# A change to a kernel

A Trainium2 kernel in raw Bass. Each change is traced through the code before it is run; then its result is given, and at the end why.

## The inputs

The reference program's inputs, by name, type and shape:

~~~text
x: float32 [128, 64, 128]
ctx_1024: float32 [128, 64, 128]
mask_BxSxS2_bf1: bool [128, 64, 64]
g_xattn: float32 [4]
g_ffn: float32 [4]
L0_xattn_Wq: float32 [128, 1024]
L0_xattn_Wk: float32 [128, 1024]
L0_xattn_Wv: float32 [128, 1024]
L0_xattn_Wo: float32 [1024, 128]
L0_ffn_W_sw: float32 [128, 8]
L0_ffn_b_sw: float32 [8]
L0_ffn_W1: float32 [8, 128, 512]
L0_ffn_b1: float32 [8, 512]
L0_ffn_W2: float32 [8, 512, 128]
L0_ffn_b2: float32 [8, 128]
L1_xattn_wq: float32 [128, 128]
L1_xattn_bq: float32 [128]
L1_xattn_wk: float32 [128, 128]
L1_xattn_bk: float32 [128]
L1_xattn_wv: float32 [128, 128]
L1_xattn_bv: float32 [128]
L1_xattn_wo: float32 [128, 128]
L1_xattn_bo: float32 [128]
L1_ffn_w1: float32 [512, 128]
L1_ffn_b1: float32 [512]
L1_ffn_w2: float32 [128, 512]
L1_ffn_b2: float32 [128]
L2_xattn_Wq: float32 [128, 128]
L2_xattn_bq: float32 [128]
L2_xattn_Wk: float32 [128, 128]
L2_xattn_bk: float32 [128]
L2_xattn_Wv: float32 [128, 128]
L2_xattn_bv: float32 [128]
L2_xattn_Wo: float32 [128, 128]
L2_xattn_bo: float32 [128]
L2_ffn_router_kernel_DE: float32 [128, 8]
L2_ffn_kernel_gating_EDF: float32 [8, 128, 256]
L2_ffn_kernel_up_EDF: float32 [8, 128, 256]
L2_ffn_kernel_down_EFD: float32 [8, 256, 128]
L3_xattn_Wq: float32 [128, 128]
L3_xattn_bq: float32 [128]
L3_xattn_Wk: float32 [128, 128]
L3_xattn_bk: float32 [128]
L3_xattn_Wv: float32 [128, 128]
L3_xattn_bv: float32 [128]
L3_xattn_Wo: float32 [128, 128]
L3_xattn_bo: float32 [128]
L3_ffn_Wg: float32 [128, 8]
L3_ffn_W1: float32 [8, 128, 512]
L3_ffn_b1: float32 [8, 512]
L3_ffn_W2: float32 [8, 512, 128]
L3_ffn_b2: float32 [8, 128]
~~~

## The kernel

This version passes the check below. Parts that the changes do not touch are left out, as marked.

~~~python
from contextlib import ExitStack
import numpy as np
import concourse.bass as bass
from concourse import mybir
P = 128
ALU = mybir.AluOpType
ACT = mybir.ActivationFunctionType
F32 = mybir.dt.float32
BF16 = mybir.dt.bfloat16
U8 = mybir.dt.uint8
I32 = mybir.dt.int32
U32 = mybir.dt.uint32
AX = mybir.AxisListType
BATCH, SEQ, D = 128, 64, 128
TOKENS = BATCH * SEQ
TILES = TOKENS // P
HEADS = 16
EXPERTS = 8
CAP = TOKENS // EXPERTS
FF = 512
FF2 = 256
SLOTS = 512
SUB = SLOTS // P
SLOT_TILES = TOKENS // SLOTS
REGION = TOKENS + SLOTS
TOP2_TILES = 2 * TOKENS // SLOTS + EXPERTS
PAD_ROWS = TOP2_TILES * SLOTS
BATCH_TILES = 8
LN_EPS = 1e-5
# ... lines 30 to 36 stand in the diff
    c[:, C_IDENT:C_IDENT + P] = np.eye(P)
    c[:, C_TRI:C_TRI + P] = np.triu(np.ones((P, P)))
    c[:, C_ONES:C_ONES + P] = 1.0
    for j in range(4):
        c[:, C_JMASK + j] = (np.arange(P) % 32) // 8 == j
# ... lines 42 to 48 stand in the diff
        self.counts = {}
    def live(self, s):
        return self.i is not None or 0 <= self.t - s < self.items
    def par(self, s, buffers=2):
        return (self.t - s) % buffers
    def item(self, s):
        return self.t - s if self.i is None else self.i * self.unroll + (self.t - s)
    def done(self, s):
        if self.i is None:
            return max(0, min(self.t - s + 1, self.items))
# ... lines 59 to 64 stand in the diff
        return self.eng.to_reg(self.i * (self.unroll // items) + (self.t - s + 1) // items)
    def landed(self, s, dmas=1):
        if self.i is None:
            return 16 * dmas * ((self.t - s) // 2 + 1) if self.t >= s else 0
        return self.eng.to_reg(self.i * (8 * dmas * self.unroll) + 16 * dmas * ((self.t - s) // 2 + 1))
def pipeline(eng, items, depth, emit, unroll=2):
    first = -(-depth // unroll) * unroll
    for t in range(first):
        emit(Step(eng, items, t))
    with eng.Fori(0, (items - first) // unroll) as i:
        for k in range(unroll):
            emit(Step(eng, items, first + k, i, unroll, depth))
    for t in range(items, items + depth - 1):
        emit(Step(eng, items, t))
def wait(eng, sem, count):
    if not (isinstance(count, int) and count <= 0):
        eng.wait_ge(sem, count)
class Phase:
    def __init__(self, nc, ctx, name):
        self.nc, self.ctx, self.name = nc, ctx, name
        self.held = []
        ctx.callback(self.clear)
    def clear(self):
        self.nc.clear_and_free_semaphores(self.held)
        self.nc.all_engine_barrier()
    def sb(self, name, shape, dt=F32):
        return self.ctx.enter_context(self.nc.sbuf_tensor(f"{self.name}_{name}", shape, dt))
    def ps(self, name, shape, dt=F32):
        return self.ctx.enter_context(self.nc.psum_tensor(f"{self.name}_{name}", shape, dt))
    def sem(self, name):
        self.held.append(self.nc.alloc_semaphore(f"{self.name}_{name}"))
        return self.held[-1]
    def sems(self, names):
        return [self.sem(n) for n in names.split()]
def load_inputs(nc, g, t):
    with ExitStack() as ctx:
        ph = Phase(nc, ctx, "setup")
        gates_raw = ph.sb("gates_raw", [P, 8])
        loaded, tanh_done, gates_in = ph.sems("loaded tanh_done gates_in")
        block = ctx.enter_context(nc.Block())
        @block.sync
        def _(sp):
            sp.dma_start(gates_raw[:, 0:4], t["g_xattn"].partition_broadcast(P)).then_inc(gates_in, 16)
            sp.dma_start(gates_raw[:, 4:8], t["g_ffn"].partition_broadcast(P)).then_inc(gates_in, 16)
            sp.dma_start(g.const[:, :], t["consts"]).then_inc(loaded, 16)
            sp.dma_start(g.x[:, :, :], t["x"].rearrange("(t p) d -> p t d", p=P)).then_inc(loaded, 16)
            sp.wait_ge(loaded, 32)
        @block.scalar
        def _(act):
            act.wait_ge(gates_in, 32)
            nc.scalar.activation(g.gate[:, :], gates_raw[:, :], ACT.Tanh).then_inc(tanh_done, 1)
        @block.vector
        def _(dve):
            nc.vector.memset(g.neg_half[:, :], -0.5).then_inc(tanh_done, 1)
            nc.vector.memset(g.eps[:, :], LN_EPS).then_inc(tanh_done, 1)
            dve.wait_ge(loaded, 32)
            nc.vector.tensor_copy(g.const_bf[:, :], g.const[:, 0:384]).then_inc(tanh_done, 1)
class Head:
    def __init__(self, ph, g, rows, ks, own):
        self.g, self.rows, self.ks, self.own = g, rows, ks, own
# ... lines 125 to 128 left out
        self.index_done, self.terms_done, self.combined = ph.sems("index_done terms_done combined")
        self.partly = [ph.sem(f"partly{k}") for k in range(ks + own - 1)]
    def gather(self, nc, pool, t, s, ready, count):
        g, n0, n2 = self.g, t.done(s), t.done(s + 2)
# ... lines 133 to 144 left out
    def combine(self, nc, pool, t, s, ready, count):
        g, n1, n2 = self.g, t.done(s), t.done(s + 1)
        landed = t.landed(s, 2 * self.ks)
        tiles = bass.ds(t.item(s) * 2, 2)
        xs = g.x[:, tiles, :]
# ... lines 150 to 168 left out
        self.g, self.w, self.bias, self.kind, self.slots, self.tiles = g, w, bias, kind, slots, tiles
# ... lines 170 to 173 left out
        self.st, self.mv = ph.sb("tail_st", [P, 2, tiles, 6]), ph.sb("tail_mv", [P, 2, tiles, 2])
        self.var_eps, self.rstd = ph.sb("tail_var_eps", [P, 2, tiles]), ph.sb("tail_rstd", [P, 2, tiles])
        self.prod = ph.sb("products", [P, tiles, EXPERTS, D])
        self.rev, self.base = ph.sb("rev", [P, EXPERTS]), ph.sb("slot_base", [P, EXPERTS])
        self.rest, self.cand = ph.sb("rest", wide), ph.sb("cand", wide)
        self.topv, self.best = ph.sb("topv", narrow), ph.sb("best", narrow)
        self.hot = [ph.sb(f"hot{k}", wide) for k in range(self.ks)]
        self.chosen, self.before, self.of_batch = ph.sb("chosen", wide, BF16), ph.sb("before", [P, EXPERTS], BF16), ph.sb("of_batch", [P, EXPERTS])
# ... lines 182 to 185 left out
        self.rows = ph.sb("rows_out", [P, 2, tiles, D])
# ... lines 187 to 193 left out
        self.ph, self.steps = ph, {}
# ... lines 195 to 220 left out
        g, par, k = self.g, t.par(s), self.tiles
        out = s + 5 + self.nb
        n0, n2, n3 = t.done(s), t.done(s + 2), t.done(s + 3)
# ... lines 224 to 274 left out
    def count(self, nc, pe, t, s, bank):
        tri, ones = self.g.const_bf[:, C_TRI:C_TRI + P], self.g.const_bf[:, C_ONES:C_ONES + P]
        chosen = self.chosen[:, :, :].rearrange("p t e -> p (t e)")
        n = BATCH_TILES * EXPERTS
        nc.tensor.matmul(bank[:, 0:n], tri, chosen, start=True, stop=False)
        for shift in range(EXPERTS, n, EXPERTS):
            nc.tensor.matmul(bank[:, shift:n], ones, chosen[:, 0:n - shift], start=False, stop=False)
        nc.tensor.matmul(bank[:, 0:n], ones, self.before[:, :].unsqueeze(1).broadcast_to([P, BATCH_TILES, EXPERTS]),
                         start=False, stop=True).then_inc(self.counted, 1)
    def read_counts(self, nc, dve, t, s, bank, neighbour=None):
# ... lines 285 to 293 left out
        g, k, V = self.g, self.tiles, nc.vector
        n0, n1, n3 = t.done(s), t.done(s + 1), t.done(s + 3)
# ... lines 296 to 396 left out
def attention_narrow(nc, g, name, gate_col, wq, bq, wk, bk, wv, bv, wo, bo, kind, mask=None, head=None, tail=None):
    ITEMS, TPI = TILES // 2, 2
    SCALE = float(1.0 / np.sqrt(np.float32(8)))
    folded = kind == "masked"
    with ExitStack() as ctx:
        ph = Phase(nc, ctx, name)
        head = head and Head(ph, g, *head)
        tail = tail and Tail(ph, g, *tail, 2)
        wq_s, wk_s, wv_s = ph.sb("wq", [P, D]), ph.sb("wk", [P, D]), ph.sb("wv", [P, 2, 64])
        wo_s = ph.sb("wo", [P, 2, 2, D]) if folded else ph.sb("wo", [P, D])
        bq_s, bk_s = ph.sb("bq", [P, 1]), ph.sb("bk", [P, 1])
        bv_s, bo_s = ph.sb("bv", [P, 64]), ph.sb("bo", [1, D])
        bq_scaled, bk_masked = ph.sb("bq_scaled", [P, 1]), ph.sb("bk_masked", [P, 4])
        ctx_t = ph.sb("ctx_t", [P, 2, 256])
        st, mv = ph.sb("st", [P, 2, TPI, 6]), ph.sb("mv", [P, 2, TPI, 2])
        var_eps, rstd = ph.sb("var_eps", [P, 2, TPI]), ph.sb("rstd", [P, 2, TPI])
        xn, xn_t = ph.sb("xn", [P, 2, TPI, D]), ph.sb("xn_t", [P, 2, 256])
        q_t, k_t = ph.sb("q_t", [P, 2, 256]), ph.sb("k_t", [P, 2, 4, 256])
        val = ph.sb("val", [P, 2, 4, 8, 18])
        prob = ph.sb("prob", [P, 2, 4, TPI, 4, 64])
        top = ph.sb("top", [P, 4, TPI, 4])
        prob_t = ph.sb("prob_t", [P, 16, P])
        recip = ph.sb("recip", [P, TPI, 8, 2])
# ... lines 420 to 423 left out
        S = ph.ps("S", [P, 4, TPI, 4, 64])
        PT = ph.ps("PT", [P, 2, 512])
        A, B = ph.ps("A", [P, 512]), ph.ps("B", [P, 512])
        weights_in, ready = ph.sem("weights_in"), ph.sem("ready")
        ctx_in = [ph.sem(f"ctx_in{k}") for k in range(2)]
# ... lines 429 to 436 left out
        block = ctx.enter_context(nc.Block())
        LOADED = 16 * (9 + (mask is not None) + folded)
        READY = 5 + (mask is not None)
        UNROLL = tail.nb if tail else 2
        DEPTH = 8
        ident = g.const[:, C_IDENT:C_IDENT + P]
# ... lines 443 to 463 left out
            def step(t):
                done_v = t.done(4)
                if t.live(2):
                    wait(sp, v_filled, done_v)
                    sp.dma_start(ctx_t[:, t.par(2), :], g.ctx_t[:, bass.ds(t.item(2) * 256, 256)]).then_inc(
                        ctx_in[t.par(2)], 16)
# ... lines 470 to 477 left out
        def _(pool):
            F = 2 if head else 0
# ... lines 480 to 677 left out
        def _(pe):
            def step(t):
# ... lines 680 to 731 left out
                if ranks_next:
# ... lines 733 to 735 left out
                    bank_read((v_drained, n5), (wo_drained if folded else ot_drained, n7), (counts_read, ranks_before))
                    tail.count(nc, pe, t, 8, A[:, 256:512])
                if t.live(4):
                    pe.wait_ge(ready, READY)
                    wait(pe, xt_drained, n2)
                    bank_read((v_drained, n5), (wo_drained if folded else ot_drained, n7))
# ... lines 742 to 747 left out
                if t.live(7) and not folded:
                    pe.wait_ge(ready, READY)
                    wait(pe, ot_drained, n7)
                    wait(pe, qk_drained, n3)
                    bank_read((o_drained, n6), (wo_drained, n8))
# ... lines 753 to 761 left out
                if t.live(6):
                    pe.wait_ge(ready, READY)
                    wait(pe, o_drained, n6)
                    wait(pe, v_drained, n4)
                    bank_read((xt_drained, n2), (wo_drained if folded else ot_drained, n7), (counts_read, ranks))
# ... lines 767 to 780 left out
                if t.live(5):
                    pe.wait_ge(ready, READY)
                    wait(pe, pt_drained[2], n5)
                    wait(pe, pt_drained[3], n5)
                    wait(pe, v_drained, n5)
                    if folded:
                        wait(pe, qk_drained, n3)
                    else:
                        wait(pe, wo_drained, n7)
                    bank_read((qk_drained, n3), (o_drained, n6))
                    for tile in range(2):
                        for b in range(2):
                            for hp in range(8):
                                col = 144 * tile + 18 * hp
                                last = nc.tensor.matmul(
                                    B[64 * b:64 * b + 64, col:col + 18],
                                    prob_t[:, 4 * (hp // 2) + 2 * tile + hp % 2, 64 * b:64 * b + 64],
# ... lines 798 to 803 stand in the diff
    with ExitStack() as ctx:
        ph = Phase(nc, ctx, "l0")
        tail = Tail(ph, g, *router, 1)
        wq_s, wk_s = ph.sb("wq", [P, 8, P]), ph.sb("wk", [P, 8, P])
        wv_s, wo_s = ph.sb("wv", [P, 2, 512]), ph.sb("wo", [P, 8, D])
        ctx_t = ph.sb("ctx_t", [P, 2, P])
        st, mv = ph.sb("st", [P, 2, 6]), ph.sb("mv", [P, 2, 2])
        var_eps, rstd = ph.sb("var_eps", [P, 2]), ph.sb("rstd", [P, 2])
        xn, xn_t = ph.sb("xn", [P, 2, D]), ph.sb("xn_t", [P, 2, P])
        q_t, k_t = ph.sb("q_t", [P, 2, 8, P]), ph.sb("k_t", [P, 2, 8, P])
        val = ph.sb("val", [P, 2, 2, 8, 64])
        prob = ph.sb("prob", [P, 2, 8, 2, 64])
        top, total, recip = ph.sb("top", [P, 2, 8]), ph.sb("total", [P, 2, 8, 2]), ph.sb("recip", [P, 8, 2])
        prob_t = ph.sb("prob_t", [P, 8, P])
        ctx_out, ctx_out_t = ph.sb("ctx_out", [P, 8, 2, 64]), ph.sb("ctx_out_t", [P, 8, P])
        S, O = ph.ps("S", [P, 2, 8, 64]), ph.ps("O", [P, 2, 8, 64])
# ... lines 820 to 823 left out
        weights_in, ready, zeroed, rows_zeroed, first_zeroed = ph.sems("weights_in ready zeroed rows_zeroed first_zeroed")
        UNROLL = tail.nb
        tail.slots_clear = (first_zeroed, 16 * DEPTH)
        ctx_in = [ph.sem(f"ctx_in{k}") for k in range(2)]
        (stats_part, stats_done, eps_done, rstd_done, xn_done, s_filled, s_drained, top_done, prob_ready,
         total_done, o_filled, recip_done, o_drained) = ph.sems(
            "stats_part stats_done eps_done rstd_done xn_done s_filled s_drained top_done prob_ready "
            "total_done o_filled recip_done o_drained")
        BANKS = [[("q0", 3), ("v0", 4), ("pt1", 5)], [("q1", 3), ("v1", 4), ("wo", 7)],
                 [("k0", 3), ("xt", 2), ("ot0", 6)], [("k1", 3), ("pt0", 5), ("ot1", 6)]]
        filled = {n: ph.sem(n + "_filled") for uses in BANKS for n, _ in uses}
        drained = {n: ph.sem(n + "_drained") for uses in BANKS for n, _ in uses}
        where = {n: b for b, uses in enumerate(BANKS) for n, _ in uses}
        ident = g.const[:, C_IDENT:C_IDENT + P]
        block = ctx.enter_context(nc.Block())
        @block.sync
        def _(sp):
            sp.dma_start(wq_s[:, :, :], t_in["L0_wq"].rearrange("d (c n) -> d c n", c=8)).then_inc(weights_in, 16)
            sp.dma_start(wk_s[:, :, :], t_in["L0_wk"].rearrange("d (c n) -> d c n", c=8)).then_inc(weights_in, 16)
            sp.dma_start(wv_s[:, :, :], t_in["L0_wv"]).then_inc(weights_in, 16)
            sp.dma_start(wo_s[:, :, :], t_in["L0_wo"].rearrange("(c p) d -> p c d", p=P)).then_inc(weights_in, 16)
            tail.load(sp)
            sp.wait_ge(zeroed, 1)
            def step(t):
                values = t.done(4)
                if t.live(2):
                    wait(sp, filled["v1"], values)
                    sp.dma_start(ctx_t[:, t.par(2), :], g.ctx_t[:, bass.ds(t.item(2) * P, P)]).then_inc(ctx_in[t.par(2)], 16)
                if t.i is None and t.t < DEPTH:
                    sp.dma_start(first_v[t.t], zeros[:, :]).then_inc(first_zeroed, 16)
                if t.live(0):
                    sp.dma_start(slots_v[bass.ds(t.item(0), 1)].rearrange("n p a -> (n p) a"), zeros[:, 0:slots_v.shape[2]]).then_inc(
                        rows_zeroed, 16)
            pipeline(sp, ITEMS, DEPTH, step)
            sp.wait_ge(rows_zeroed, 16 * ITEMS)
        @block.gpsimd
        def _(pool):
            def step(t):
                n0 = t.done(0)
                if t.live(0):
                    pool.wait_ge(ready, 1)
                    wait(pool, stats_done, n0)
                    nc.gpsimd.tensor_tensor(var_eps[:, t.par(0):t.par(0) + 1], mv[:, t.par(0), 1:2], g.eps[:, 0:1],
                                            ALU.add).then_inc(eps_done, 1)
                    pool.wait_ge(ready, 1)
                    wait(pool, eps_done, n0)
                    nc.gpsimd.tensor_tensor(rstd[:, t.par(0):t.par(0) + 1], var_eps[:, t.par(0):t.par(0) + 1],
                                            g.neg_half[:, 0:1], ALU.pow).then_inc(rstd_done, 1)
                tail.pool(nc, pool, t, 8)
            pipeline(pool, ITEMS, 8 + tail.depth(), step, UNROLL)
            tail.finish(pool, ITEMS)
        @block.vector
        def _(dve):
# ... lines 877 to 880 left out
            def step(t):
                n0, n1, n2, n3, n4, n5, n6, n7 = (t.done(s) for s in range(8))
# ... lines 883 to 923 left out
                    nc.vector.scalar_tensor_tensor(xs, R[:, where["wo"], 0:D].unsqueeze(1), g.gate[:, 0:1], xs,
                                                   ALU.mult, ALU.add).then_inc(drained["wo"], 1)
# ... lines 926 to 1067 left out
        ph = Phase(nc, ctx, name)
# ... lines 1069 to 1076 left out
        expert, row, used = ph.sb("expert", [P, TOP2_TILES]), ph.sb("row", [P, TOP2_TILES]), ph.sb("used", [P, TOP2_TILES])
        end_row = ph.sb("end_row", [P, E], I32)
        TOT = ph.ps("TOT", [P, E])
        shifted, soft_ready, diff_ready, diff_exp, chained, counted, ends_known, rows_zeroed = ph.sems(
            "shifted soft_ready diff_ready diff_exp chained counted ends_known rows_zeroed")
        block = ctx.enter_context(nc.Block())
        V = nc.vector
        @block.sync
        def _(sp):
            if ks == 2:
                sp.wait_ge(ends_known, 1)
                for e in range(E):
                    end = sp.value_load(end_row[0:1, e:e + 1], min_val=PAD_ROWS, max_val=PAD_ROWS + E * REGION - SLOTS)
                    sp.dma_start(g.slots[bass.ds(end, SLOTS)].rearrange("(p s) d -> p s d", s=SUB), zero_rows[:, :, :]).then_inc(
                        rows_zeroed, 16)
                sp.wait_ge(rows_zeroed, 16 * E)
# ... lines 1093 to 1174 left out
        def _(act):
            if kind == "first":
                return
            act.wait_ge(shifted, 1)
            nc.scalar.activation(soft[:, :, :], soft[:, :, :], ACT.Exp).then_inc(soft_ready, 1)
            if ks == 2:
                act.wait_ge(shifted, 2)
                nc.scalar.activation(second[:, :], second[:, :], ACT.Exp).then_inc(soft_ready, 1)
                act.wait_ge(diff_ready, 1)
                nc.scalar.activation(second[:, :], second[:, :], ACT.Exp).then_inc(diff_exp, 1)
        @block.tensor
        def _(pe):
            if ks == 2:
                ones = g.const_bf[:, C_ONES:C_ONES + P]
                nc.tensor.matmul(TOT[:, :], ones, g.total_by_row[:, :], start=True, stop=True).then_inc(counted, 1)
# ... lines 1190 to 1193 left out
        ph = Phase(nc, ctx, "combine")
# ... lines 1195 to 1197 left out
        block = ctx.enter_context(nc.Block())
# ... lines 1199 to 1202 left out
        def _(pool):
            for n in range(GROUPS):
                if n >= 4:
                    pool.wait_ge(term_done, n - 3)
                for tile in range(n * GROUP, n * GROUP + GROUP):
                    pool.indirect_dma_start(got[:, n % 4, tile % GROUP, :], None, rows,
                                            bass.IndirectOffsetOnAxis(ap=g.get[0][:, tile:tile + 1], axis=0),
                                            bounds_check=rows.shape[0] - 1, oob_is_err=False).then_inc(arrived[n % 4], 16)
        @block.vector
        def _(dve):
            for n in range(GROUPS):
                dve.wait_ge(arrived[n % 4], 16 * GROUP * (n // 4 + 1))
                if n >= 2:
                    dve.wait_ge(added, n - 1)
                nc.vector.tensor_tensor(term[:, n % 2, :, :], got[:, n % 4, :, :],
                                        g.weight[0][:, tiles(n)].unsqueeze(2).broadcast_to([P, GROUP, D]), ALU.mult).then_inc(term_done, 1)
                dve.wait_ge(term_done, n + 1)
                nc.vector.tensor_tensor(g.x[:, tiles(n), :], g.x[:, tiles(n), :], term[:, n % 2, :, :], ALU.add).then_inc(added, 1)
        @block.sync
        def _(sp):
            for n in range(GROUPS):
                sp.wait_ge(added, n + 1)
                sp.dma_start(out_v[:, tiles(n), :], g.x[:, tiles(n), :]).then_inc(stored, 16)
            sp.wait_ge(stored, 16 * GROUPS)
def experts(nc, g, name, slots, rows, w1, b1, w2, b2, kind):
    dynamic = kind == "silu"
    ITEMS = TOP2_TILES if dynamic else SLOT_TILES
    DEPTH = 5
    FC = 2 if dynamic else 4
    C = ERF_C if kind == "gelu" else 1.0
    with ExitStack() as ctx:
        ph = Phase(nc, ctx, name)
        xs = ph.sb("xs", [P, 2, SUB, D])
# ... lines 1236 to 1241 left out
        X, Y, H = ph.ps("X", [P, 512]), ph.ps("Y", [P, 512]), ph.ps("H", [P, 4, 512])
# ... lines 1243 to 1248 left out
        block = ctx.enter_context(nc.Block())
# ... lines 1250 to 1382 left out
def bitlinear_ffn(nc, g, t_in):
    ITEMS, DEPTH, UNROLL = TILES // 2, 11, 4
    gate_col = 5
    with ExitStack() as ctx:
        ph = Phase(nc, ctx, "bit")
# ... lines 1388 to 1393 left out
        st, mv = ph.sb("st", [P, 2, 2, 6]), ph.sb("mv", [P, 2, 2, 2])
        var_eps, rstd = ph.sb("var_eps", [P, 2, 2]), ph.sb("rstd", [P, 2, 2])
        xn, hid = ph.sb("xn", [P, 4, 2, D]), ph.sb("hid", [P, 4, 2, FF])
        ssq, big = ph.sb("ssq", [P, 2, 4, 2]), ph.sb("big", [P, 2, 4, 2])
        root, unit, inv = ph.sb("root", [P, 2, 2]), ph.sb("unit", [P, 2, 2]), ph.sb("inv", [P, 2, 2])
        mult, deq = ph.sb("mult", [P, 2, 4, 2]), ph.sb("deq", [P, 2, 4, 2])
# ... lines 1400 to 1404 left out
        XT, H = ph.ps("XT", [P, 1024], BF16), ph.ps("H", [P, 2, FF])
        HT, Y, W = ph.ps("HT", [P, 8, P], BF16), ph.ps("Y", [P, 512]), ph.ps("W", [P, 512])
# ... lines 1407 to 1412 left out
        block = ctx.enter_context(nc.Block())
        V = nc.vector
        @block.sync
        def _(sp):
            sp.dma_start(w_raw[0][:, :], t_in["B_w1"]).then_inc(weights_in, 16)
            sp.dma_start(w_raw[1][:, :].rearrange("p (c d) -> p c d", c=4), t_in["B_w2"].rearrange("(c p) d -> p c d", p=P)).then_inc(
                weights_in, 16)
            sp.dma_start(b1_s[:, :], t_in["B_b1"].partition_broadcast(P)).then_inc(weights_in, 16)
            sp.dma_start(b2_s[:, :], t_in["B_b2"].partition_broadcast(P)).then_inc(weights_in, 16)
# ... lines 1422 to 1556 left out
        def _(act):
            def step(t):
# ... lines 1559 to 1571 left out
                if t.live(3):
# ... lines 1573 to 1575 left out
                    for k in range(2):
                        last = nc.scalar.activation(x_round[:, k, :], xn[:, t.par(3, 4), k, :], ACT.Identity, bias=magic[:, :],
                                                    scale=mult[:, 0, t.par(3, 4), k:k + 1])
# ... lines 1579 to 1591 left out
                if t.live(8):
# ... lines 1593 to 1595 left out
                    for k in range(2):
                        last = nc.scalar.activation(h_round[:, k, :], hid[:, t.par(8, 4), k, :], ACT.Identity, bias=magic[:, :],
                                                    scale=mult[:, 1, t.par(8, 4), k:k + 1])
# ... lines 1599 to 1601 left out
        def _(pe):
            pe.wait_ge(w_summed, 1)
            nc.tensor.matmul(W[:, 0:2], g.const[:, C_ONES:C_ONES + P], w_sum[:, :], start=True, stop=True).then_inc(w_totalled, 1)
            ident = g.const_bf[:, C_IDENT:C_IDENT + P]
            def step(t):
                n4, n5, n6, n9, n10, n11 = (t.done(s) for s in (4, 5, 6, 9, 10, 11))
                if t.live(4):
                    pe.wait_ge(ready, 1)
                    wait(pe, xq_done, n4)
                    wait(pe, xt_drained, n5)
# ... lines 1612 to 1614 left out
                if t.live(5):
                    pe.wait_ge(ready, 1)
                    wait(pe, xt_drained, n5)
                    wait(pe, h_read, n6)
# ... lines 1619 to 1639 left out
def build(nc, t, out):
    with ExitStack() as ctx:
        g = G()
        g.x = ctx.enter_context(nc.sbuf_tensor("x_stream", [P, TILES, D], F32))
        g.const = ctx.enter_context(nc.sbuf_tensor("const_table", [P, C_COLS], F32))
        g.const_bf = ctx.enter_context(nc.sbuf_tensor("const_bf", [P, 384], BF16))
        g.gate = ctx.enter_context(nc.sbuf_tensor("gates", [P, 8], F32))
        g.neg_half = ctx.enter_context(nc.sbuf_tensor("neg_half", [P, 8], F32))
        g.eps = ctx.enter_context(nc.sbuf_tensor("eps", [P, 8], F32))
        g.ctx_t = t["ctx_t"]
        g.slots = nc.dram_tensor("slots", [PAD_ROWS + EXPERTS * REGION, D], F32).ap()
        load_inputs(nc, g, t)
        def sb(name, shape, dt=F32):
            return ctx.enter_context(nc.sbuf_tensor(name, shape, dt))
        g.xn, g.logits = sb("xn_all", [P, TILES, D]), sb("logits", [P, TILES, EXPERTS])
        g.get = [sb(f"get{k}", [P, TILES], U32) for k in range(2)]
        g.weight = [sb(f"weight{k}", [P, TILES]) for k in range(2)]
        g.put = [sb(f"put{k}", [P, TILES], U32) for k in range(2)]
        g.keep, g.put_row = sb("keep", [P, TILES]), [sb(f"put_row{k}", [P, TILES]) for k in range(2)]
        g.tile_expert, g.tile_row = sb("tile_expert", [P, TOP2_TILES], I32), sb("tile_row", [P, TOP2_TILES], I32)
        g.total_by_row = sb("total_by_row", [P, EXPERTS], BF16)
        def moe(n, slots, kind, act_kind, col):
            rows = nc.dram_tensor(f"rows{n}", [PAD_ROWS if kind == "top2" else TOKENS, D], F32).ap()
            weigh(nc, g, f"weigh{n}", kind, col)
            experts(nc, g, f"experts{n}", slots, rows, t[f"F{n}_w1"], t.get(f"F{n}_b1"), t[f"F{n}_w2"], t.get(f"F{n}_b2"), act_kind)
            return rows
# ... lines 1666 to 1673 stand in the diff
        rows2 = moe(2, g.slots, "top2", "silu", 6)
        attention_narrow(nc, g, "l3", 3, t["L3_wq"], t["L3_bq"], t["L3_wk"], t["L3_bk"], t["L3_wv"], t["L3_bv"],
                         t["L3_wo"], t["L3_bo"], "stable", head=(rows2, 2, False), tail=(t["F3_wg"], None, "gated", first_rows))
        rows3 = moe(3, first_rows, "gated", "relu", 7)
# ... lines 1678 to 1684 stand in the diff
        return r.transpose(0, 2, 1, 3).reshape(w.shape[0], 2, -1)
    for n, p, tr in (("L1", "L1_xattn_w", True), ("L2", "L2_xattn_W", False), ("L3", "L3_xattn_W", True)):
        for m in "qkvo":
            w = a[p + m]
# ... lines 1689 to 1695 stand in the diff
    o["F3_wg"], o["F2_wg"] = a["L3_ffn_Wg"].T, a["L2_ffn_router_kernel_DE"].T
    for n in (0, 3):
        for m in ("W1", "b1", "W2", "b2"):
            o[f"F{n}_{m.lower()}"] = a[f"L{n}_ffn_{m}"]
        o[f"F{n}_b1"] = o[f"F{n}_b1"].reshape(EXPERTS, 4, P).transpose(0, 2, 1)
    o["F2_w1"] = np.concatenate([a["L2_ffn_kernel_gating_EDF"], a["L2_ffn_kernel_up_EDF"]], axis=2)
    o["F2_w2"] = a["L2_ffn_kernel_down_EFD"]
    o["B_w1"], o["B_w2"] = a["L1_ffn_w1"].T, a["L1_ffn_w2"].T
    o["B_b1"], o["B_b2"] = a["L1_ffn_b1"], a["L1_ffn_b2"]
    o["L2_wo"] = a["L2_xattn_Wo"].reshape(2, 64, D).transpose(1, 0, 2)
    return {k: np.ascontiguousarray(v) for k, v in o.items()}
def kernel(**inputs):
    import numpy as _np
    import concourse.bacc as _bacc
# ... lines 1710 to 1719 left out
~~~

## The check

Each version is built for the chip and then run in the instruction-level simulator with its race detector on. The run must end, and the outputs must be finite and agree with the reference within bounds. A version can fail by a data race, a semaphore race, a deadlock, NaN or inf, wrong values, a read of memory that it has not written, or a refusal by the build. The simulator fills memory that was never written with NaN and refuses most reads of bytes that still belong to an earlier tile. The race detector takes semaphore waits and drains, with what follows from them, as order. Queue order serves between TensorE's matmuls and transposes, except in the row-tile case below; on another engine it does not order a compute instruction's write after an earlier compute instruction's read, whatever the distance. It also counts as data races, when nothing orders them, two engines on one PSUM bank and 32-partition quadrant, reads included; two matmuls from different row tiles of one tiling mode into one bank and quadrant; and two Pool instructions in which different Q7 cores both read or both write the same 16 partitions, the cores being counted from each operand's start partition. A wait on an engine's compute instruction covers its earlier compute instructions. Most reads of SBUF or PSUM bytes last written under another tensor's name are refused, padding included.

## Change 1, to the kernel above

~~~diff
--- before.py
+++ after.py
@@ -30,7 +30,7 @@
 ERF_C = float(np.sqrt(2.0) / 1.41421)
 MAGIC = 1.5 * 2.0 ** 23
 BIG = 3.0e38
-C_IDENT, C_TRI, C_ONES, C_JMASK, C_ECOL, C_BLK, C_ITEM = 0, 128, 256, 384, 388, 396, 412
+C_IDENT, C_TRI, C_ONES, C_JMASK, C_ECOL, C_BLK, C_SUMS, C_ITEM = 0, 128, 256, 384, 388, 396, 412, 476
 C_COLS = C_ITEM + TOP2_TILES
 def constants():
     c = np.zeros((P, C_COLS), np.float32)
@@ -42,7 +42,14 @@
     c[:, C_ECOL:C_ECOL + EXPERTS] = np.arange(EXPERTS)
     c[:, C_BLK:C_BLK + 16] = np.arange(16) * SLOTS
     c[:, C_ITEM:] = np.arange(TOP2_TILES)
+    for a in range(2):
+        for h in range(2):
+            c[64 * h:64 * h + 64, C_SUMS + 32 * a + 8 * (2 * a + h):C_SUMS + 32 * a + 8 * (2 * a + h) + 8] = 1.0
     return c
+def top_selector():
+    row, col = np.arange(P)[:, None] % 32, np.arange(512)[None, :]
+    split, tile, j = row // 8, row % 8 // 4, row % 4
+    return -((split < 3) & (tile == col // 256) & (j == col % 256 // 64)).astype(np.float32)
 class Step:
     def __init__(self, eng, items, t, i=None, unroll=2, depth=None):
         self.eng, self.items, self.t, self.i, self.unroll, self.depth = eng, items, t, i, unroll, depth
@@ -59,6 +66,10 @@
         if s not in self.counts:
             self.counts[s] = self.eng.to_reg(self.i * self.unroll + (self.t - s + 1))
         return self.counts[s]
+    def count(self, s):
+        if self.i is None:
+            return max(0, self.t - s + 1)
+        return self.eng.to_reg(self.i * self.unroll + (self.t - s + 1))
     def batches(self, s, items):
         if self.i is None:
             return max(0, min(self.t - s + 1, self.items)) // items
@@ -798,6 +809,301 @@
                                     val[:, t.par(5), 2 * tile + b, hp, :], start=True, stop=True)
                     last.then_inc(o_filled, 1)
             pipeline(pe, ITEMS, DEPTH + 5 if tail else DEPTH, step, UNROLL)
+def attention_transposed(nc, g, name, gate_col, wq, bq, wk, bk, wv, bv, wo, bo, sel_in, head):
+    ITEMS, DEPTH, UNROLL = TILES // 2, 8, 4
+    SCALE = float(1.0 / np.sqrt(np.float32(8)))
+    with ExitStack() as ctx:
+        ph = Phase(nc, ctx, name)
+        head = Head(ph, g, *head)
+        wq_s, wk_s, wv_s, wo_s = ph.sb("wq", [P, D]), ph.sb("wk", [P, D]), ph.sb("wv", [P, 2, 64]), ph.sb("wo", [P, D])
+        bq_s, bk_s, bv_s, bo_s = ph.sb("bq", [P, 1]), ph.sb("bk", [P, 1]), ph.sb("bv", [P, 1]), ph.sb("bo", [1, D])
+        bq_scaled, bk_masked, bv_three = ph.sb("bq_scaled", [P, 1]), ph.sb("bk_masked", [P, 4]), ph.sb("bv_three", [P, 3])
+        bias, bias_rest = ph.sb("bias", [3, D]), ph.sb("bias_rest", [3, D])
+        bias_part, bias_rows = ph.sb("bias_part", [3, 3, D], BF16), ph.sb("bias_rows", [3, D], BF16)
+        sel_raw, sel = ph.sb("sel_raw", [P, 512]), ph.sb("sel", [P, 4, P], BF16)
+        ctx_t = ph.sb("ctx_t", [P, 4, 256])
+        st, mv = ph.sb("st", [P, 2, 2, 6]), ph.sb("mv", [P, 2, 2, 2])
+        var_eps, rstd = ph.sb("var_eps", [P, 2, 2]), ph.sb("rstd", [P, 2, 2])
+        xn, xn_t = ph.sb("xn", [P, 2, 2, D]), ph.sb("xn_t", [P, 2, 256])
+        q_t, k_m = ph.sb("q_t", [P, 4, 256]), ph.sb("k_m", [P, 4, 4, 4, 64])
+        val = ph.sb("val", [P, 2, 4, 4, 8, 8])
+        top, rest = ph.sb("top", [P, 4, 8]), ph.sb("rest", [P, 4, 8])
+        split, top_t = ph.sb("split", [P, 4, 4, 8], BF16), ph.sb("top_t", [P, P], BF16)
+        prob_t = ph.sb("prob_t", [P, 2, 4, 2, 2, P])
+        recip, out_t = ph.sb("recip", [P, 256]), ph.sb("out_t", [P, 2, 256])
+        X = ph.ps("X", [P, 4, 512])
+        A, B, C, W = ph.ps("A", [P, 512]), ph.ps("B", [P, 512]), ph.ps("C", [P, 512]), ph.ps("W", [P, 512])
+        (weights_in, ready, cleared, chained, bias_filled, stats_part, stats_done, eps_done, rstd_done, xn_done, a_filled, a_drained, qk_filled, qk_drained,
+         s_filled, top_done, hi_done, rest_done, mid_done, split_done, st_filled, prob_ready,
+         o_filled, recip_done, o_drained, w_filled, w_drained) = ph.sems(
+            "weights_in ready cleared chained bias_filled stats_part stats_done eps_done rstd_done xn_done a_filled a_drained qk_filled qk_drained "
+            "s_filled top_done hi_done rest_done mid_done split_done st_filled prob_ready "
+            "o_filled recip_done o_drained w_filled w_drained")
+        ctx_in = [ph.sem(f"ctx_in{k}") for k in range(4)]
+        block = ctx.enter_context(nc.Block())
+        ident = g.const[:, C_IDENT:C_IDENT + P]
+        LOADED, READY = 16 * 9, 1
+        def ctx_landed(t, s):
+            if t.i is None:
+                return 16 * ((t.t - s) // 4 + 1) if t.t >= s else 0
+            return t.eng.to_reg(t.i * 16 + 16 * ((t.t - s) // 4 + 1))
+        @block.sync
+        def _(sp):
+            sp.dma_start(wq_s[:, :], wq).then_inc(weights_in, 16)
+            sp.dma_start(wk_s[:, :], wk).then_inc(weights_in, 16)
+            sp.dma_start(wv_s[:, :, :], wv).then_inc(weights_in, 16)
+            sp.dma_start(wo_s[:, :], wo).then_inc(weights_in, 16)
+            sp.dma_start(bq_s[:, :], bq).then_inc(weights_in, 16)
+            sp.dma_start(bk_s[:, :], bk).then_inc(weights_in, 16)
+            sp.dma_start(bv_s[:, :], bv).then_inc(weights_in, 16)
+            sp.dma_start(bo_s[:, :], bo).then_inc(weights_in, 16)
+            sp.dma_start(sel_raw[:, :], sel_in).then_inc(weights_in, 16)
+            def step(t):
+                if t.live(1):
+                    wait(sp, a_filled, t.count(2))
+                    sp.dma_start(ctx_t[:, t.par(1, 4), :], g.ctx_t[:, bass.ds(t.item(1) * 256, 256)]).then_inc(
+                        ctx_in[t.par(1, 4)], 16)
+            pipeline(sp, ITEMS, DEPTH, step, UNROLL)
+        @block.gpsimd
+        def _(pool):
+            def step(t):
+                if t.live(0):
+                    head.gather(nc, pool, t, 0, ready, READY)
+                if t.live(1):
+                    head.combine(nc, pool, t, 1, ready, READY)
+                if t.live(2):
+                    pool.wait_ge(ready, READY)
+                    wait(pool, stats_done, t.done(2))
+                    nc.gpsimd.tensor_tensor(var_eps[:, t.par(2), :], mv[:, t.par(2), :, 1], g.eps[:, 0:2], ALU.add).then_inc(eps_done, 1)
+                    pool.wait_ge(ready, READY)
+                    wait(pool, eps_done, t.done(2))
+                    nc.gpsimd.tensor_tensor(rstd[:, t.par(2), :], var_eps[:, t.par(2), :], g.neg_half[:, 0:2], ALU.pow).then_inc(rstd_done, 1)
+            pipeline(pool, ITEMS, 3, step, UNROLL)
+        @block.vector
+        def _(dve):
+            V = nc.vector
+            V.memset(val[:, :, :, :, :, :], 0.0).then_inc(cleared, 1)
+            V.memset(split[:, :, :, :], 0.0).then_inc(cleared, 1)
+            dve.wait_ge(weights_in, LOADED)
+            V.tensor_scalar(bq_scaled[:, :], bq_s[:, :], SCALE, None, ALU.mult)
+            V.tensor_tensor(bk_masked[:, :], g.const[:, C_JMASK:C_JMASK + 4], bk_s[:, :].broadcast_to([P, 4]), ALU.mult)
+            V.tensor_copy(bv_three[:, :], bv_s[:, :].broadcast_to([P, 3])).then_inc(chained, 1)
+            V.tensor_copy(sel[:, :, :], sel_raw[:, :].rearrange("p (a n) -> p a n", a=4))
+            dve.wait_ge(bias_filled, 1)
+            V.tensor_copy(bias[:, :], W[0:3, 0:D]).then_inc(chained, 1)
+            dve.wait_ge(chained, 2)
+            V.tensor_copy(bias_part[:, 0, :], bias[:, :]).then_inc(chained, 1)
+            dve.wait_ge(chained, 3)
+            V.tensor_tensor(bias_rest[:, :], bias[:, :], bias_part[:, 0, :], ALU.subtract).then_inc(chained, 1)
+            dve.wait_ge(chained, 4)
+            V.tensor_copy(bias_part[:, 1, :], bias_rest[:, :]).then_inc(chained, 1)
+            dve.wait_ge(chained, 5)
+            V.tensor_tensor(bias_part[:, 2, :], bias_rest[:, :], bias_part[:, 1, :], ALU.subtract).then_inc(chained, 1)
+            dve.wait_ge(chained, 6)
+            V.tensor_scalar(bias[:, :], bias_part[:, 0, :], g.const[0:3, C_IDENT:C_IDENT + 1], None, ALU.mult).then_inc(chained, 1)
+            dve.wait_ge(chained, 7)
+            V.scalar_tensor_tensor(bias_rest[:, :], bias_part[:, 1, :], g.const[0:3, C_IDENT + 1:C_IDENT + 2], bias[:, :],
+                                   ALU.mult, ALU.add).then_inc(chained, 1)
+            dve.wait_ge(chained, 8)
+            V.scalar_tensor_tensor(bias_rows[:, :], bias_part[:, 2, :], g.const[0:3, C_IDENT + 2:C_IDENT + 3], bias_rest[:, :],
+                                   ALU.mult, ALU.add).then_inc(chained, 1)
+            dve.wait_ge(chained, 9)
+            dve.wait_ge(cleared, 2)
+            V.memset(recip[:, 0:1], 0.0).then_inc(ready, 1)
+            def step(t):
+                n0, n1, n3, n4, n5, n6, n7 = (t.done(s) for s in (0, 1, 3, 4, 5, 6, 7))
+                if t.live(4):
+                    dve.wait_ge(ready, READY)
+                    wait(dve, s_filled, n4)
+                    V.tensor_reduce(top[:, :, :].rearrange("p r a -> p (r a)"), X[:, :, :].rearrange("p r (a k) -> p (r a) k", k=64),
+                                    AX.X, ALU.max).then_inc(top_done, 1)
+                if t.live(0):
+                    dve.wait_ge(ready, READY)
+                    wait(dve, head.combined, n0)
+                    for tile in range(2):
+                        last = V.bn_stats(st[:, t.par(0), tile, :], g.x[:, bass.ds(t.item(0) * 2 + tile, 1), :])
+                    last.then_inc(stats_part, 1)
+                if t.live(4):
+                    dve.wait_ge(ready, READY)
+                    wait(dve, top_done, n4)
+                    wait(dve, w_filled, t.count(5))
+                    V.tensor_copy(split[:, :, 0, :], top[:, :, :]).then_inc(hi_done, 1)
+                if t.live(0):
+                    dve.wait_ge(ready, READY)
+                    wait(dve, stats_part, n0)
+                    for tile in range(2):
+                        last = V.bn_aggr(mv[:, t.par(0), tile, :], st[:, t.par(0), tile, :])
+                    last.then_inc(stats_done, 1)
+                if t.live(4):
+                    dve.wait_ge(ready, READY)
+                    wait(dve, hi_done, n4)
+                    V.tensor_tensor(rest[:, :, :], top[:, :, :], split[:, :, 0, :], ALU.subtract).then_inc(rest_done, 1)
+                if t.live(4):
+                    dve.wait_ge(ready, READY)
+                    wait(dve, rest_done, n4)
+                    V.tensor_copy(split[:, :, 1, :], rest[:, :, :]).then_inc(mid_done, 1)
+                if t.live(1):
+                    dve.wait_ge(ready, READY)
+                    wait(dve, rstd_done, n1)
+                    wait(dve, a_filled, n3)
+                    for tile in range(2):
+                        last = V.tensor_scalar(
+                            xn[:, t.par(1), tile, :].unsqueeze(1), g.x[:, bass.ds(t.item(1) * 2 + tile, 1), :],
+                            mv[:, t.par(1), tile, 0:1], rstd[:, t.par(1), tile:tile + 1], ALU.subtract, ALU.mult)
+                    last.then_inc(xn_done, 1)
+                if t.live(4):
+                    dve.wait_ge(ready, READY)
+                    wait(dve, mid_done, n4)
+                    V.tensor_tensor(split[:, :, 2, :], rest[:, :, :], split[:, :, 1, :], ALU.subtract).then_inc(split_done, 1)
+                if t.live(6):
+                    dve.wait_ge(ready, READY)
+                    wait(dve, o_filled, n6)
+                    V.reciprocal(recip[:, :], C[:, 256:512]).then_inc(recip_done, 1)
+                    dve.wait_ge(ready, READY)
+                    wait(dve, recip_done, n6)
+                    V.tensor_tensor(out_t[:, t.par(6), :], C[:, 0:256], recip[:, :], ALU.mult).then_inc(o_drained, 1)
+                if t.live(4) or t.live(7):
+                    dve.wait_ge(ready, READY)
+                    wait(dve, w_filled, t.count(4))
+                    if t.live(4):
+                        last = V.tensor_copy(top_t[:, :], W[:, 256:384])
+                    if t.live(7):
+                        xs = g.x[:, bass.ds(t.item(7) * 2, 2), :]
+                        last = V.scalar_tensor_tensor(xs, W[:, 0:256].rearrange("p (t d) -> p t d", t=2),
+                                                      g.gate[:, gate_col:gate_col + 1], xs, ALU.mult, ALU.add)
+                    last.then_inc(w_drained, 1)
+            pipeline(dve, ITEMS, DEPTH, step, UNROLL)
+        @block.scalar
+        def _(act):
+            def step(t):
+                n3, n5 = t.done(3), t.done(5)
+                if t.live(3):
+                    act.wait_ge(ready, READY)
+                    wait(act, qk_filled, n3)
+                    for j in range(4):
+                        nc.scalar.activation(k_m[:, t.par(3, 4), :, j, :], B[:, 256:512].rearrange("p (b k) -> p b k", b=4), ACT.Identity,
+                                             bias=bk_masked[:, j:j + 1], scale=g.const[:, C_JMASK + j:C_JMASK + j + 1])
+                    nc.scalar.activation(q_t[:, t.par(3, 4), :], B[:, 0:256], ACT.Identity, bias=bq_scaled[:, :],
+                                         scale=SCALE).then_inc(qk_drained, 1)
+                if t.live(2) or t.live(5):
+                    act.wait_ge(ready, READY)
+                    wait(act, a_filled, t.count(2))
+                    if t.live(2):
+                        last = nc.scalar.copy(xn_t[:, t.par(2), :], A[:, 0:256])
+                    if t.live(5):
+                        for h in range(2):
+                            rows = slice(64 * h, 64 * h + 64)
+                            last = nc.scalar.copy(val[rows, t.par(5), :, :, h::6, :].rearrange("p b r a c -> p (b r) a c"),
+                                                  A[rows, 256:512].rearrange("p (b a c) -> p b a c", a=2, c=8))
+                    last.then_inc(a_drained, 1)
+                if t.live(5):
+                    act.wait_ge(ready, READY)
+                    wait(act, st_filled, n5)
+                    nc.scalar.activation(prob_t[:, t.par(5), :, :, :, :].rearrange("p r t a q -> p (r t a q)"),
+                                         X[:, :, :].rearrange("p r n -> p (r n)"), ACT.Exp).then_inc(prob_ready, 1)
+            pipeline(act, ITEMS, DEPTH, step, UNROLL)
+        @block.tensor
+        def _(pe):
+            pe.wait_ge(weights_in, LOADED)
+            pe.wait_ge(chained, 1)
+            nc.tensor.matmul(W[0:3, 0:D], bv_three[:, :], wo_s[:, :], start=True, stop=False)
+            nc.tensor.matmul(W[0:3, 0:D], g.const[0:1, C_ONES:C_ONES + 3], bo_s[:, :], start=False, stop=True).then_inc(bias_filled, 1)
+            def step(t):
+                n2, n3, n4, n5, n6, n7 = (t.done(s) for s in range(2, 8))
+                if t.live(4):
+                    pe.wait_ge(ready, READY)
+                    wait(pe, qk_drained, n4)
+                    wait(pe, prob_ready, t.done(6))
+                    for tile in range(2):
+                        for r in range(4):
+                            for b in range(2):
+                                rows = slice(32 * r, 32 * r + 32)
+                                seq = slice(128 * tile + 64 * b, 128 * tile + 64 * b + 64)
+                                last = nc.tensor.matmul(
+                                    X[64 * b:64 * b + 64, r, 256 * tile:256 * tile + 256], q_t[rows, t.par(4, 4), seq],
+                                    k_m[rows, t.par(4, 4), 2 * tile + b, :, :].rearrange("p j k -> p (j k)"), start=True, stop=True)
+                    last.then_inc(s_filled, 1)
+                if t.live(3):
+                    pe.wait_ge(ready, READY)
+                    wait(pe, a_drained, n3)
+                    wait(pe, ctx_in[t.par(3, 4)], ctx_landed(t, 3))
+                    wait(pe, qk_drained, n4)
+                    nc.tensor.matmul(B[:, 256:512], wk_s[:, :], ctx_t[:, t.par(3, 4), :], start=True, stop=True)
+                    nc.tensor.matmul(B[:, 0:256], wq_s[:, :], xn_t[:, t.par(3), :], start=True, stop=True).then_inc(qk_filled, 1)
+                if t.live(2) or t.live(5):
+                    pe.wait_ge(ready, READY)
+                    wait(pe, a_drained, t.count(3))
+                    if t.live(2):
+                        wait(pe, xn_done, n2)
+                        for tile in range(2):
+                            last = nc.tensor.transpose(A[:, P * tile:P * tile + P], xn[:, t.par(2), tile, :], ident)
+                    if t.live(5):
+                        for b in range(4):
+                            for h in range(2):
+                                last = nc.tensor.matmul(A[64 * h:64 * h + 64, 256 + 64 * b:256 + 64 * b + 64],
+                                                        ctx_t[:, t.par(5, 4), 64 * b:64 * b + 64], wv_s[:, h, :],
+                                                        start=True, stop=True)
+                    last.then_inc(a_filled, 1)
+                if t.live(5):
+                    pe.wait_ge(ready, READY)
+                    wait(pe, top_done, t.done(4))
+                    wait(pe, w_drained, t.count(5))
+                    for tile in range(2):
+                        for a in range(2):
+                            for r in range(4):
+                                rows = slice(32 * r, 32 * r + 32)
+                                col = 256 * tile + 128 * a
+                                nc.tensor.matmul(X[:, r, col:col + 128], sel[rows, 2 * tile + a, :], top_t[rows, :],
+                                                 start=tile == 0 and a == 0, stop=False)
+                    for tile in range(2):
+                        for a in range(2):
+                            for b in range(2):
+                                for r in range(4):
+                                    rows = slice(32 * r, 32 * r + 32)
+                                    col = 256 * tile + 128 * a + 64 * b
+                                    last = nc.tensor.matmul(
+                                        X[:, r, col:col + 64],
+                                        k_m[rows, t.par(5, 4), 2 * tile + b, 2 * a:2 * a + 2, :].rearrange("p j k -> p (j k)"),
+                                        q_t[rows, t.par(5, 4), 128 * tile + 64 * b:128 * tile + 64 * b + 64],
+                                        start=False, stop=(tile, a, b) == (1, 1, 1))
+                    last.then_inc(st_filled, 1)
+                if t.live(6):
+                    pe.wait_ge(ready, READY)
+                    wait(pe, prob_ready, n6)
+                    wait(pe, a_drained, t.count(3))
+                    wait(pe, o_drained, n7)
+                    for tile in range(2):
+                        for b in range(2):
+                            for a in range(2):
+                                for r in range(4):
+                                    col = 128 * tile + 64 * b
+                                    nc.tensor.matmul(
+                                        C[32 * r:32 * r + 32, col:col + 64],
+                                        val[:, t.par(6), 2 * tile + b, r, 4 * a:4 * a + 4, :].rearrange("p j c -> p (j c)"),
+                                        prob_t[:, t.par(6), r, tile, a, 64 * b:64 * b + 64], start=a == 0, stop=a == 1)
+                        for a in range(2):
+                            for r in range(4):
+                                col = 256 + 128 * tile
+                                last = nc.tensor.matmul(
+                                    C[32 * r:32 * r + 32, col:col + 128], g.const[:, C_SUMS + 32 * a:C_SUMS + 32 * a + 32],
+                                    prob_t[:, t.par(6), r, tile, a, :], start=a == 0, stop=a == 1)
+                    last.then_inc(o_filled, 1)
+                if t.live(4) or t.live(7):
+                    pe.wait_ge(ready, READY)
+                    wait(pe, w_drained, t.count(5))
+                    if t.live(4):
+                        wait(pe, split_done, n4)
+                        last = nc.tensor.matmul(W[:, 256:384], split[:, :, :, :].rearrange("p r s a -> p (r s a)"),
+                                                g.const_bf[:, C_IDENT:C_IDENT + P], start=True, stop=True)
+                    if t.live(7):
+                        wait(pe, o_drained, n7)
+                        nc.tensor.matmul(W[:, 0:256], g.const_bf[0:3, C_ONES:C_ONES + P],
+                                         bias_rows[:, :].unsqueeze(1).broadcast_to([3, 2, D]), start=True, stop=False)
+                        for tile in range(2):
+                            last = nc.tensor.matmul(W[:, P * tile:P * tile + P], out_t[:, t.par(7), P * tile:P * tile + P], wo_s[:, :],
+                                                    start=False, stop=tile == 1)
+                    last.then_inc(w_filled, 1)
+            pipeline(pe, ITEMS, DEPTH, step, UNROLL)
 def attention_wide(nc, g, t_in, router):
     ITEMS, DEPTH = TILES, 8
     SCALE = 1.0 / 8.0
@@ -1666,8 +1972,8 @@
         first_rows = g.slots[0:TOKENS]
         attention_wide(nc, g, t, (t["F0_wg"], t["F0_bg"], "first", first_rows))
         rows0 = moe(0, first_rows, "first", "gelu", 4)
-        attention_narrow(nc, g, "l1", 1, t["L1_wq"], t["L1_bq"], t["L1_wk"], t["L1_bk"], t["L1_wv"], t["L1_bv"],
-                         t["L1_wo"], t["L1_bo"], "softmax", head=(rows0, 1, True))
+        attention_transposed(nc, g, "l1", 1, t["L1_wq"], t["L1_bq"], t["L1_wk"], t["L1_bk"], t["L1_wv"], t["L1_bv"],
+                             t["L1_wo"], t["L1_bo"], t["top_sel"], head=(rows0, 1, True))
         bitlinear_ffn(nc, g, t)
         attention_narrow(nc, g, "l2", 2, t["L2_wq"], t["L2_bq"], t["L2_wk"], t["L2_bk"], t["L2_wv"], t["L2_bv"],
                          t["L2_wo"], t["L2_bo"], "masked", t["mask"], tail=(t["F2_wg"], None, "top2", g.slots))
@@ -1678,7 +1984,7 @@
         combine_and_store(nc, g, rows3, out)
 def lay_out(a):
     o = {"x": a["x"].reshape(TOKENS, D), "ctx_t": a["ctx_1024"].reshape(TOKENS, D).T,
-         "g_xattn": a["g_xattn"], "g_ffn": a["g_ffn"], "consts": constants()}
+         "g_xattn": a["g_xattn"], "g_ffn": a["g_ffn"], "consts": constants(), "top_sel": top_selector()}
     o["mask"] = a["mask_BxSxS2_bf1"].view(np.uint8).reshape(TILES, P, SEQ).transpose(1, 0, 2)
     def halves(w):
         r = w.reshape(w.shape[0], 8, 2, -1)
@@ -1689,7 +1995,7 @@
             w = w.T if tr else w
             o[f"{n}_w{m}"] = halves(w) if m == "v" else w
             b = a[f"{n}_xattn_b{m}"]
-            o[f"{n}_b{m}"] = {"v": halves(b[None])[0], "o": b[None]}.get(m, b[:, None])
+            o[f"{n}_b{m}"] = {"v": b[:, None] if n == "L1" else halves(b[None])[0], "o": b[None]}.get(m, b[:, None])
     o["L0_wq"], o["L0_wk"], o["L0_wo"] = a["L0_xattn_Wq"], a["L0_xattn_Wk"], a["L0_xattn_Wo"]
     o["L0_wv"] = halves(a["L0_xattn_Wv"])
     o["F0_wg"], o["F0_bg"] = a["L0_ffn_W_sw"].T, a["L0_ffn_b_sw"]
~~~

### Trace

1. Diff, in order.
 - Constants: `C_SUMS` at 412, `C_ITEM` to 476, so `C_COLS` is 516. A block of ones is added, and `top_selector`.
 - `Step.count`: an uncapped counter.
 - `attention_transposed`: new phase. PSUM is X (4 banks), A, B, C, W. SBUF includes 4-deep `ctx_t`, `q_t`, `k_m`; 2-deep `xn`, `xn_t`, `val`, `prob_t`, `out_t`; single `top`, `rest`, `split`, `top_t`, `recip`. About 27 semaphores plus four `ctx_in`.
 - `build`: l1 now uses it. `lay_out` adds `top_sel`, and L1's `bv` becomes a column.

2. Constants. The new columns end before 412+32+24+8 = 476, so nothing overlaps `C_ITEM`. In `-(...).astype(np.float32)` the method binds before the minus, so no boolean is negated. The nine weight DMAs give 144 = `LOADED`.

3. Space. PSUM is 4+4 = 8 banks, exactly full, as S, PT, A, B were. In SBUF the phase adds about 16 KiB each for `k_m` and `prob_t`, 8 KiB for `val`, and roughly 64 KiB in all besides Head. Globals are about 72 KiB. That is far from 208 KiB.

4. Loop shape. ITEMS 32, unroll 4: with depth 8, `first`=8, 6 trips, then t=32..38. Pool with depth 3: first 4, 7 trips, then t=32, 33. All parities (2 and 4) divide the unroll. Stage 7 handles item 31 at t=38.

5. Is uncapped `count` matched by increments? `a_filled` fires for every t=2..36, so after step t it holds t-1 = `count(2)`. `w_filled` and `w_drained` fire for t=4..38 and hold t-3 = `count(4)`. At t=37 stage 6 waits `a_drained` for `count(3)`=35; the ACT steps 2..36 give 35. These agree.

6. `ctx_t`. SP at t waits `a_filled`>=t-1, then overwrites slot (t-1)%4, whose item t-5 is last read by PE's value matmuls of step t. That is the group it waited for. PE's K matmul at t needs item t-3, which SP issued at t-2. `ctx_landed` adds 16 per trip per semaphore, and item m+4 is issued only after PE waited for m, so one semaphore never has two DMAs in flight.

7. X. S for item t-4 waits `prob_ready` done(6)=t-5, so ACT's exp of step t-1 is over. DVE reduces after `s_filled`. ST of item t-5 waits `top_done` t-3. ACT exp waits `st_filled`. Could DVE and ACT read a bank together? No: `st_filled` follows `top_done`, and the next `s_filled` follows `prob_ready`.

8. Row tiles. Each S and ST matmul on rows 32r writes bank r alone, so two row tiles never share a bank. For ST, `start=tile == 0 and a == 0` clears bank r over all quadrants. The later selector matmuls find clear bits and overwrite; the K·Q matmuls then accumulate on columns already written. The Trainium skill states exactly this per-column rule.

9. C: for each (tile, b), a=0 starts quadrant r and a=1 adds before the next start there. The sums do the same. W: the transpose group is complete before the `start=True` on columns 0:256, which clears bits, not data. The bias, then two tile products, add. A and B hold only single matmuls with start.

10. `top` to `top_t`. `split` flattened is 32r+8s+4·tile+j, and the selector decodes split=row//8, tile=row%8//4, j=row%4. Its column 256·tile+128a+64h+k means j=2a+h, the same as `k_m[.., 2a:2a+2, :]`. Three bf16 parts carry the maximum; part 3 is zero by the memset.

11. `val`. The slice `h::6` gives h and h+6, i.e. 6a+h = 4a+(2a+h), so `4a:4a+4` has only j=2a+h nonzero for rows of half h. The sums matrix uses 32a+8(2a+h), the same place. Output partitions are 32r+8j+c, natural head order, matching `wo` rows and the column `bv`. Every element of `val` is zeroed before `ready`.

12. Bias: `bv_three`·Wo + bo lands identically in three rows. Chained waits 2..9 order each step, and identity columns 0, 1, 2 pick the high, middle and low parts. Softmax weights sum to 1, so adding bv·Wo once is right. PE's `chained`>=1 needs only the first increment.

13. Overwrites on DVE. Is `top` rewritten while `rest` still reads it? PE's W group of t-1 waited `split_done`, so `s_filled` of t follows those reads. `rest` and `split` part 0 are covered by `hi_done` and `top_done`. `split` against PE: `w_filled` count(5), the group of t-1. `top_t` against ST of t: the same step's `w_filled`, issued after ST. `recip` and `out_t`: `o_filled` of t follows PE's `o_drained` t-6 and its W group of t-1.

14. Other buffers. `xn` slot of item t-3: `a_filled` done(3)=t-2, the transpose of t-1. `xn_t`: ACT waits `a_filled` of t, issued after B of t-1 and t. `k_m` and `q_t` slot (t-3)%4: item t-7 was last read in ST of t-2, before `qk_filled` of t. `val` and `prob_t`: item t-7 was read in step t-1, before `a_filled` or `st_filled` of t.

15. Statistics. `st` of item t is rewritten after `combined`, which pool gives after waiting for `stats_done` of item t-2. `mv`: `stats_part` covers the DVE read at t-1, which itself followed `rstd_done`. `var_eps` and `rstd`: `stats_done` of item t-2 follows the `xn` work of DVE step t-3. The bodies of `gather` and `combine` are left out.

16. Deadlock. DVE at t needs PE's S of t, W of t-1, A of t-1, O of t, W of t. PE's O of t needs `top_done` of t (earlier in DVE), `xn_done` t-1, and ACT t-1. W of t needs `split_done` of t, which DVE issues before its `o_filled` wait. At t=4 the waits on done(6) and count(5) are zero. Pool runs a step ahead of DVE and needs only `stats_done` of two items earlier. No cycle appears.

17. Legality. GpSimd touches SBUF only. Each two-input DVE instruction has at most one PSUM input. SBUF inputs start at partition 0. DVE and ACT write no PSUM. Each matmul output stays within a bank, at most 256 columns. bf16 operands are paired with bf16. The `val` copy merges (b r), leaving three free dims on both sides.

18. Weighing. No fault was found on any traced schedule. The riskiest new access is X, holding S of one item and then ST of the previous one; it is closed by `wait(pe, top_done, t.done(4))` and `wait(pe, prob_ready, t.done(6))`. Residual risk lies in the unseen Head bodies, and in builder limits such as registers for the uncached `count`. The forecast is a pass.

Verdict before the run: it passes the check (chance of passing: 82 in 100).

### Result

The version failed with a data race.

~~~text
PsumBankConflict: PSUM bank conflict (core 0): PE WRITE(l1_X) and the earlier Activation READ(l1_X) both use PSUM bank 0, partitions 0-31, and nothing orders them: the earlier instruction is Activation instruction #926 and engine PE is only synchronized with Activation instructions through #925.
Prior Instruction I-9186 : ACT Activation wait:S[l1_st_filled]>=31 out=[dt.float32@l1_prob_t_set:[[4096, 128], [1, 2048]]] in=[dt.float32@l1_X_set:[[2048, 128], [1, 2048]], 0, 1, 0] func=ActivationFunctionType.Exp  update:S[l1_prob_ready]++1
Current Instruction I-10857 :  PE Matmult wait:S[l1_w_drained]>=32 out=[dt.float32@l1_X_set:[[2048, 128], [1, 128]]] in=[dt.bfloat16@l1_top_t_set:[[128, 32], [1, 128]], dt.bfloat16@l1_sel_set:[[512, 32], [1, 128]]] start_tensor_calc=True stop_tensor_calc=False tile_size=(32, 128) tile_position=(0, 0) 
~~~

## Trying a fix

The message pairs PE's first selector matmul, which waits `w_drained` >= 32, with ACT's exp, which waits `st_filled` >= 31. Since `t.count(5)` is t-4, the matmul belongs to t=36, item 31; the exp is that of item 30, ACT step 35. PE knows ACT only through #925, and the exp is #926. The change put `wait(pe, prob_ready, t.done(6))` only under `if t.live(4):`. At t=36 that stage would be item 32, so it is skipped, while stage 5 still overwrites X; `top_done` and `w_drained` order DVE alone. Step 7 missed this drain step. The selector group needs `prob_ready` >= 31, which is `done(6)` there. The wait belongs in stage 5; stage 4 keeps its own, because S writes X earlier in the step. The other printed stages carry their own bank waits through the drain.

~~~diff
--- before.py
+++ after.py
@@ -1048,4 +1048,5 @@
                     pe.wait_ge(ready, READY)
                     wait(pe, top_done, t.done(4))
+                    wait(pe, prob_ready, t.done(6))
                     wait(pe, w_drained, t.count(5))
                     for tile in range(2):
~~~

At t=36 the new wait asks for 31 exps, those of ACT steps 5 to 35, so bank X is free before the selectors write. Item 30's exp needs only the previous step's `st_filled`, so no cycle arises; in earlier steps stage 4 has already waited for the same count. `done(6)` is cached, so no further register is needed. What remains is a fault at t=37 or 38, or wrong values, hidden by the early stop. Chance of passing: 88 in 100.

The patched version passed the check.

The pass bears out the cause, though the patched version was not run on a chip. The patch cures the fault. Up to t=35 the added wait asks for a count that stage 4 has already met, so it gives up only the racing overlap at t=36. The forecast's "needs only the previous step's `st_filled`" leaves out ACT's waits for `ready` and for `a_filled` of step 35; both are met before that `st_filled`, so its conclusion that no cycle arises stands.

## Why change 1 failed

A wait orders what follows it on the queue after the increments that it counted; a step that skips the wait gets no newer count from it. Up to t=35 the wait in the scores block, ahead of ST on PE's queue, protected ST as well. At t=36, before the selectors, PE's newest knowledge of ACT comes from `a_drained` >= 34, which ACT reaches before it issues the `Exp` of step 35. The Trainium skill's PSUM page says that a TensorE write against a ScalarE read in one bank and quadrant raises an error, and that colliding reads mostly return wrong data. A chip is exposed too; whether the two overlap in time there was not run.

The trace in hindsight. Step 7 went wrong: it took the wait in the scores block as present in every step. Step 4 had listed the drain steps t=32..38, yet X was never traced at t=36, where item 31 still passes through ST and the scores block is gone.

Step 5 looked at t=37, but only to match counters. Listing the waits that PE passes at t=36 before the selectors (`ready` 1, `a_drained` 34, `top_done` 32, `w_drained` 32) would have shown that none covers ACT's exp of step 35.

Step 18 repeated the error by naming `wait(pe, prob_ready, t.done(6))` as a line that closes X. In the patched version that line stands in the ST block as well.

To carry over. In a software pipeline whose stages share a buffer, trace the fill and drain steps in which some block is not live, and check whether a remaining access relied on a wait inside a skipped block and whether another wait still covers it.
